# Per-group loading of the fixed stack rows, later storing of the last batch's parts, and reordered second-half statistics in a fused attention and expert kernel

A Trainium2 kernel in raw Bass, reviewed for correctness before it was run.

## The reference

~~~python
import numpy as np
import jax
import jax.numpy as jnp
def _softmax(x, axis=-1):
    return jax.nn.softmax(x, axis=axis)
def _gelu(x):
    return jax.nn.gelu(x, approximate=True)
def _silu(x):
    return jax.nn.silu(x)
def _sigmoid(x):
    return jax.nn.sigmoid(x)
def _layernorm(x, axis=-1, eps=1e-05):
    m = jnp.mean(x, axis=axis, keepdims=True)
    v = jnp.var(x, axis=axis, keepdims=True)
    return (x - m) / jnp.sqrt(v + eps)
def _scatter_add(tgt, idx, src, axis=0):
    return tgt.at[idx].add(src)
def _segment_sum(src, seg, n):
    return jax.ops.segment_sum(src, seg, n)
kernel_name = 'mk_recurrent_d1_jaxref_r8_885042'
def setup_inputs(seed: int=0):
    np.random.seed(seed)
    _w = jnp.asarray
    def _L0_attn_setup():
        import jax, jax.numpy as jnp
        import numpy as np
        NUM_HEADS = 16
        NUM_UNITS = 128
        NEG = -2.0 ** 32 + 1.0
        EPS = 1e-08
        def _attention(x, Wq, bq, Wk, bk, Wv, bv, gamma, beta):
            B, T, C = x.shape
            H = NUM_HEADS
            U = NUM_UNITS
            dh = U // H
            Q = jax.nn.relu(x @ Wq + bq)
            K = jax.nn.relu(x @ Wk + bk)
            V = jax.nn.relu(x @ Wv + bv)
            Qh = Q.reshape(B, T, H, dh)
            Kh = K.reshape(B, T, H, dh)
            Vh = V.reshape(B, T, H, dh)
            scores = jnp.einsum('bqhd,bkhd->bhqk', Qh, Kh) / np.sqrt(dh)
            key_mask = jnp.sign(jnp.abs(jnp.sum(x, axis=-1)))
            scores = jnp.where(key_mask[:, None, None, :] == 0, NEG, scores)
            tril = jnp.tril(jnp.ones((T, T), dtype=scores.dtype))
            scores = jnp.where(tril[None, None, :, :] == 0, NEG, scores)
            attn = jax.nn.softmax(scores, axis=-1)
            query_mask = jnp.sign(jnp.abs(jnp.sum(x, axis=-1)))
            attn = attn * query_mask[:, None, :, None]
            out = jnp.einsum('bhqk,bkhd->bqhd', attn, Vh).reshape(B, T, U)
            out = out + x
            mean = jnp.mean(out, axis=-1, keepdims=True)
            var = jnp.mean((out - mean) ** 2, axis=-1, keepdims=True)
            normalized = (out - mean) / jnp.sqrt(var + EPS)
            return gamma * normalized + beta
        key = jax.random.key(seed)
        ks = jax.random.split(key, 8)
        B, T, C = (2, 256, 128)
        U = NUM_UNITS
        x = jax.random.normal(ks[0], (B, T, C), dtype=jnp.float32)
        s = 1.0 / np.sqrt(C)
        Wq = jax.random.normal(ks[1], (C, U), dtype=jnp.float32) * s
        Wk = jax.random.normal(ks[2], (C, U), dtype=jnp.float32) * s
        Wv = jax.random.normal(ks[3], (C, U), dtype=jnp.float32) * s
        bq = jnp.zeros((U,), dtype=jnp.float32)
        bk = jnp.zeros((U,), dtype=jnp.float32)
        bv = jnp.zeros((U,), dtype=jnp.float32)
        gamma = jnp.ones((U,), dtype=jnp.float32)
        beta = jnp.zeros((U,), dtype=jnp.float32)
        return {'x': x, 'Wq': Wq, 'bq': bq, 'Wk': Wk, 'bk': bk, 'Wv': Wv, 'bv': bv, 'gamma': gamma, 'beta': beta}
    _L0_attn_in = _L0_attn_setup()
    def _L0_ffn_setup():
        import jax, jax.numpy as jnp
        import numpy as np
        MICRO_BATCHES = 2
        TOP_K = 2
        NUM_EXPERTS = 8
        B, S, D = (4, 512, 128)
        H = 4 * D
        key = jax.random.key(seed)
        ks = jax.random.split(key, 8)
        s = 0.02
        return {'x': jax.random.normal(ks[0], (B, S, D), jnp.float32), 'ln_scale': jnp.ones((D,), jnp.float32), 'ln_bias': jnp.zeros((D,), jnp.float32), 'attn_w': jax.random.normal(ks[1], (D, D), jnp.float32) * s, 'attn_b': jnp.zeros((D,), jnp.float32), 'gate_w': jax.random.normal(ks[2], (NUM_EXPERTS, D), jnp.float32) * s, 'w1': jax.random.normal(ks[3], (NUM_EXPERTS, D, H), jnp.float32) * s, 'b1': jnp.zeros((NUM_EXPERTS, H), jnp.float32), 'w2': jax.random.normal(ks[4], (NUM_EXPERTS, H, D), jnp.float32) * s, 'b2': jnp.zeros((NUM_EXPERTS, D), jnp.float32), 'next_w': jax.random.normal(ks[5], (D, D), jnp.float32) * s, 'next_b': jnp.zeros((D,), jnp.float32)}
    _L0_ffn_in = _L0_ffn_setup()
    _d = {'L0_attn_x': _L0_attn_in['x'], 'L0_attn_Wq': _L0_attn_in['Wq'], 'L0_attn_bq': _L0_attn_in['bq'], 'L0_attn_Wk': _L0_attn_in['Wk'], 'L0_attn_bk': _L0_attn_in['bk'], 'L0_attn_Wv': _L0_attn_in['Wv'], 'L0_attn_bv': _L0_attn_in['bv'], 'L0_attn_gamma': _L0_attn_in['gamma'], 'L0_attn_beta': _L0_attn_in['beta'], 'L0_ffn_ln_scale': _L0_ffn_in['ln_scale'], 'L0_ffn_ln_bias': _L0_ffn_in['ln_bias'], 'L0_ffn_attn_w': _L0_ffn_in['attn_w'], 'L0_ffn_attn_b': _L0_ffn_in['attn_b'], 'L0_ffn_gate_w': _L0_ffn_in['gate_w'], 'L0_ffn_w1': _L0_ffn_in['w1'], 'L0_ffn_b1': _L0_ffn_in['b1'], 'L0_ffn_w2': _L0_ffn_in['w2'], 'L0_ffn_b2': _L0_ffn_in['b2'], 'L0_ffn_next_w': _L0_ffn_in['next_w'], 'L0_ffn_next_b': _L0_ffn_in['next_b']}
    _x0 = _d['L0_attn_x']
    _d['L0_attn_x'] = jax.random.normal(jax.random.fold_in(jax.random.key(seed), 1), (8, 512, 128), dtype=_x0.dtype)
    del _x0
    return _d
def reference(L0_attn_x, L0_attn_Wq, L0_attn_bq, L0_attn_Wk, L0_attn_bk, L0_attn_Wv, L0_attn_bv, L0_attn_gamma, L0_attn_beta, L0_ffn_ln_scale, L0_ffn_ln_bias, L0_ffn_attn_w, L0_ffn_attn_b, L0_ffn_gate_w, L0_ffn_w1, L0_ffn_b1, L0_ffn_w2, L0_ffn_b2, L0_ffn_next_w, L0_ffn_next_b):
    def _L0_attn_ref(x, Wq, bq, Wk, bk, Wv, bv, gamma, beta):
        import jax, jax.numpy as jnp
        import numpy as np
        NUM_HEADS = 16
        NUM_UNITS = 128
        NEG = -2.0 ** 32 + 1.0
        EPS = 1e-08
        def _attention(x, Wq, bq, Wk, bk, Wv, bv, gamma, beta):
            B, T, C = x.shape
            H = NUM_HEADS
            U = NUM_UNITS
            dh = U // H
            Q = jax.nn.relu(x @ Wq + bq)
            K = jax.nn.relu(x @ Wk + bk)
            V = jax.nn.relu(x @ Wv + bv)
            Qh = Q.reshape(B, T, H, dh)
            Kh = K.reshape(B, T, H, dh)
            Vh = V.reshape(B, T, H, dh)
            scores = jnp.einsum('bqhd,bkhd->bhqk', Qh, Kh) / np.sqrt(dh)
            key_mask = jnp.sign(jnp.abs(jnp.sum(x, axis=-1)))
            scores = jnp.where(key_mask[:, None, None, :] == 0, NEG, scores)
            tril = jnp.tril(jnp.ones((T, T), dtype=scores.dtype))
            scores = jnp.where(tril[None, None, :, :] == 0, NEG, scores)
            attn = jax.nn.softmax(scores, axis=-1)
            query_mask = jnp.sign(jnp.abs(jnp.sum(x, axis=-1)))
            attn = attn * query_mask[:, None, :, None]
            out = jnp.einsum('bhqk,bkhd->bqhd', attn, Vh).reshape(B, T, U)
            out = out + x
            mean = jnp.mean(out, axis=-1, keepdims=True)
            var = jnp.mean((out - mean) ** 2, axis=-1, keepdims=True)
            normalized = (out - mean) / jnp.sqrt(var + EPS)
            return gamma * normalized + beta
        return _attention(x, Wq, bq, Wk, bk, Wv, bv, gamma, beta)
    def _L0_ffn_ref(x, ln_scale, ln_bias, attn_w, attn_b, gate_w, w1, b1, w2, b2, next_w, next_b):
        import jax, jax.numpy as jnp
        import numpy as np
        MICRO_BATCHES = 2
        TOP_K = 2
        NUM_EXPERTS = 8
        B, S, D = (4, 512, 128)
        H = 4 * D
        b, s, d = x.shape
        flat = x.reshape(b * s, d)
        mu = jnp.mean(flat, axis=-1, keepdims=True)
        var = jnp.mean((flat - mu) ** 2, axis=-1, keepdims=True)
        xn = (flat - mu) * jax.lax.rsqrt(var + 1e-05) * ln_scale + ln_bias
        x_attn = xn @ attn_w.T + attn_b + flat
        logits = x_attn @ gate_w.T
        _vals, _idx = jax.lax.top_k(logits, TOP_K)
        e = w1.shape[0]
        n = b * s // (MICRO_BATCHES * e)
        xe = x_attn.reshape(MICRO_BATCHES, e, n, d)
        h = jax.nn.gelu(jnp.einsum('mend,edh->menh', xe, w1) + b1[None, :, None, :], approximate=False)
        eo = jnp.einsum('menh,ehd->mend', h, w2) + b2[None, :, None, :]
        eo = eo.reshape(b * s, d)
        out = jax.nn.gelu(eo @ next_w.T + next_b, approximate=False)
        return out.reshape(b, s, d)
    x = L0_attn_x
    xn = _layernorm(x, axis=-1)
    s = _L0_attn_ref(xn, L0_attn_Wq, L0_attn_bq, L0_attn_Wk, L0_attn_bk, L0_attn_Wv, L0_attn_bv, L0_attn_gamma, L0_attn_beta)
    g = _silu(_L0_ffn_ref(xn, L0_ffn_ln_scale, L0_ffn_ln_bias, L0_ffn_attn_w, L0_ffn_attn_b, L0_ffn_gate_w, L0_ffn_w1, L0_ffn_b1, L0_ffn_w2, L0_ffn_b2, L0_ffn_next_w, L0_ffn_next_b))
    x = x + s * g
    return x
_drawn_inputs = setup_inputs
def setup_inputs(seed=0):
    import zlib
    import numpy as np
    out = dict(_drawn_inputs(seed))
    spreads = {'L0_attn_bq': (0.0, 0.8),
     'L0_attn_bk': (0.0, 0.8),
     'L0_attn_bv': (0.0, 0.8),
     'L0_attn_gamma': (1.0, 0.6),
     'L0_attn_beta': (0.0, 0.8),
     'L0_ffn_ln_scale': (1.0, 0.6),
     'L0_ffn_ln_bias': (0.0, 0.8),
     'L0_ffn_attn_b': (0.0, 0.8),
     'L0_ffn_b1': (0.0, 0.8),
     'L0_ffn_b2': (0.0, 0.8),
     'L0_ffn_next_b': (0.0, 0.8)}
    factors = {'L0_attn_Wq': 8.0,
     'L0_attn_Wk': 8.0,
     'L0_attn_Wv': 8.0,
     'L0_ffn_attn_w': 8.0,
     'L0_ffn_w1': 8.0,
     'L0_ffn_w2': 8.0,
     'L0_ffn_next_w': 7.827}
    for name, (base, spread) in spreads.items():
        noise = np.random.default_rng([zlib.crc32(name.encode()), seed]).standard_normal(out[name].shape)
        drawn = base * np.exp(spread * noise) if base else spread * noise
        out[name] = jnp.asarray(drawn.astype(out[name].dtype))
    for name, factor in factors.items():
        out[name] = (out[name] * factor).astype(out[name].dtype)
    return out
~~~

## The kernel before

This version passed the check below.

Parts that the change does not touch are left out, as marked.

~~~python
from contextlib import ExitStack
import concourse.bass as bass
from concourse import mybir
F32 = mybir.dt.float32
BF16 = mybir.dt.bfloat16
I32 = mybir.dt.int32
ALU = mybir.AluOpType
ACT = mybir.ActivationFunctionType
AX = mybir.AxisListType
P = 128
B, T, C = 8, 512, 128
HEADS, DH = 16, 8
E, HID = 8, 512
MB = 2
NT = B * T // P
TB = T // P
STEPS = B // MB
MT = NT // MB
LOADS = ((0, 2 * TB), (2 * TB, 2 * TB), (4 * TB, NT - 4 * TB))
GROUPS = ((0, 4 * TB), (4 * TB, 2 * TB), (6 * TB, 2 * TB))
FIRST = {t0 // TB: k for k, (t0, n) in enumerate(GROUPS)}
EC = T // 2
HC = HID // P
G = 4
NG = HEADS // G
PARTS = 3
VW = DH + 1
SPLIT = PARTS * PARTS * DH
MROW = SPLIT
LIVE = MROW + 1 + PARTS
BLOCK = 3
BAR_ROWS = 48
STACK = LIVE + BAR_ROWS
assert BAR_ROWS * BLOCK >= P and STACK <= P
QROWS = PARTS * DH + 1 + PARTS
BAR_KEYS = (0.0, 2.0 ** -37, 2.0 ** 13, 2.0 ** 63)
BAR_QUERIES = (-2.0 ** 62, -2.0 ** 12, -2.0 ** -38)
STORES = (PARTS + 1, 2 * PARTS - 1)
BIG = 2.0 ** 100
HELD = 22
LATE_ROWS = {2: 6, 5: 8}
IDLE_PRODUCTS = 8
SCALE = float(DH) ** -0.5
RSQRT_SEED = 0x5F3759DF
TOP12 = -4096
class Tokens:
    def __init__(self, eng):
        self.eng, self.counts = eng, {}
    def next(self, sem, n=1):
        key = id(sem)
        count = self.counts.get(key, (sem, 0))[1] + n
        self.counts[key] = (sem, count)
        return count
    def settle(self):
        for sem, count in self.counts.values():
            self.eng.sem_inc(sem, -count)
# ... lines 57 to 77 left out
def build_program(nc, ctx, x, wq, wk, wv, wattn, wnext, w1, w2, cols, rows, out):
    def sb(name, shape, dt=F32, where=ctx):
        return where.enter_context(nc.sbuf_tensor(name, shape, dt))
    def sem(name):
        return ctx.enter_context(nc.semaphore(name))
    x_tiles = x.rearrange("b (n p) c -> p (b n) c", p=P)
    out_tiles = out.rearrange("b (n p) c -> p (b n) c", p=P)
    q_dram = nc.dram_tensor("q_scratch", (B, QROWS, HEADS, T), BF16, kind="Internal").ap()
    k_dram = nc.dram_tensor("k_scratch", (B, 2 * PARTS - 1, DH, HEADS, T), BF16, kind="Internal").ap()
    mask_dram = nc.dram_tensor("mask_scratch", (NT, P), BF16, kind="Internal").ap()
    x_all = sb("x_all", [P, NT, C])
    xn_all = sb("xn_all", [P, NT, C])
    gate_all = sb("gate_all", [P, NT, C])
    v_all = sb("v_all", [P, NT, HEADS * VW])
    zero_all = sb("zero_all", [P, NT])
    live_all = sb("live_all", [P, NT])
    ones_b = sb("ones_b", [PARTS, T], BF16)
    ident = sb("ident", [P, P])
    ident_b = sb("ident_b", [P, P], BF16)
    bar_q = sb("bar_q", [BAR_ROWS, T], BF16)
    bar_k = sb("bar_k", [BAR_ROWS, T], BF16)
    q_fixed = sb("q_fixed", [HEADS, 1 + PARTS, T], BF16)
    rows_sb = sb("rows_sb", [P, 4, C])
    half = sb("half", [P, 2, C])
    UNIT_DMAS = 16 * (2 * PARTS + 1)
    w1_room, w2_room = sb("w1_room", [P, E * HID]), sb("w2_room", [P, E * HC * C])
    assert NG * G * T == 2 * E * HID == 2 * E * HC * C
    w1_sb = w1_room[:, :].rearrange("p (e h) -> p e h", e=E)
    w2_sb = w2_room[:, :].rearrange("p (e j d) -> p e j d", e=E, j=HC)
    def stack_of(room):
        return room[:, :].bitcast(BF16).rearrange("p (g h t) -> p g h t", g=NG, h=G)
    q_own, k_own = sb("q_own", [P, E * HID]), sb("k_own", [P, E * HID])
    qx, kx = [stack_of(q_own), stack_of(w1_room)], [stack_of(k_own), stack_of(w2_room)]
    stack_in = [[sem(f"stack_in{par}_{g}") for g in range(NG)] for par in range(2)]
    mask_in = sem("first_mask_in")
    fixed_in = [sem("fixed_in_even"), sem("fixed_in_odd")]
    banks = ctx.enter_context(nc.psum_tensor("banks", [P, 8, 512], F32))
    def load_queries(sp, b, par, g):
        for r in range(PARTS):
            n = QROWS if r == PARTS - 1 else PARTS * DH
            src = q_dram[bass.ds(b, 1), 0:n, G * g:G * g + G, :].rearrange("b r h t -> (b r) (h t)")
            sp.dma_start(qx[par][PARTS * DH * r:PARTS * DH * r + n, g].rearrange("p h t -> p (h t)"),
                         src).then_inc(stack_in[par][g], 16)
    def load_keys(sp, b, par, g):
        for r in range(PARTS):
            src = k_dram[bass.ds(b, 1), r:r + PARTS, :, G * g:G * g + G, :].rearrange("b p d h t -> (b p d) (h t)")
            sp.dma_start(kx[par][PARTS * DH * r:PARTS * DH * (r + 1), g].rearrange("p h t -> p (h t)"),
                         src).then_inc(stack_in[par][g], 16)
    def load_mask(sp, b, par, g, done):
        src = mask_dram[bass.ds(b * TB, TB), :].rearrange("n t -> (n t)")
        sp.dma_start(kx[par][MROW:MROW + 1, g],
                     src.unsqueeze(0).unsqueeze(0).broadcast_to([1, G, T])).then_inc(done, 16)
    def load_fixed(sp, par):
        sp.dma_start(kx[par][MROW + 1:LIVE].rearrange("p g h t -> p (g h) t"),
                     ones_b[:, :].unsqueeze(1).broadcast_to([PARTS, HEADS, T])).then_inc(fixed_in[par], 16)
        for stack, bar in ((kx[par], bar_k), (qx[par], bar_q)):
            sp.dma_start(stack[LIVE:STACK].rearrange("p g h t -> p (g h) t"),
                         bar[:, :].unsqueeze(1).broadcast_to([BAR_ROWS, HEADS, T])).then_inc(fixed_in[par], 16)
    SLOTS, RING = 4, 3
    S0, ST0, OT = 0, SLOTS, SLOTS + RING
    with ExitStack() as one:
        def s1(name, shape, dt=F32):
            return sb(name, shape, dt, one)
        wq_sb, wk_sb, wv_sb = s1("wq_sb", [P, C]), s1("wk_sb", [P, C]), s1("wv_sb", [P, C])
        wattn_sb, wnext_sb = s1("wattn_sb", [P, C]), s1("wnext_sb", [P, C])
        cols_sb = s1("cols_sb", [P, cols.shape[1]])
        bq, bk, ln_scale, ln_bias, attn_b = (cols_sb[:, k:k + 1] for k in range(5))
        b2 = [cols_sb[:, 5 + e:6 + e] for e in range(E)]
        b1 = [[cols_sb[:, 5 + E + HC * e + j:6 + E + HC * e + j] for j in range(HC)] for e in range(E)]
        ones_p = s1("ones_p", [P, P], BF16)
        bias_rest = s1("bias_rest", [P, 2, C])
        bias_part = s1("bias_part", [P, PARTS, 2, C], BF16)
        bias_rows = s1("bias_rows", [P, 2, C], BF16)
        s16, s8, s4 = s1("s16", [P, NT, 16]), s1("s8", [P, NT, 2, 4]), s1("s4", [P, NT, 4])
# ... lines 152 to 168 left out
        maskT = s1("maskT", [NT, P], BF16)
        parts = s1("parts", [P, 2, 2, PARTS, T], BF16)
        TRX, TRL, QB, KB, VB, XB, H0B = range(7)
        x_in = [sem(f"x_in{k}") for k in range(len(LOADS))]
        rows_in, bias_ready = sem("rows_in"), sem("bias_ready")
        pool_self = sem("pool_self")
# ... lines 175 to 195 left out
        mean, var, a, v2, y, y2, t, t2, s, sh, sl, r, nr, rem, t3 = (small[:, k, :] for k in range(15))
        def store_parts(sp, i, o):
            for k in range((PARTS, 2 * PARTS - 1)[o]):
                part = k_dram[i:i + 1, k] if o == 1 else q_dram[i:i + 1, DH * k:DH * k + DH]
                dst = part.rearrange("b d h t -> (b h) d t")
                sp.dma_start(dst, parts[:, i % 2, o, k % PARTS, :]).then_inc(parts_out[i % 2][o], 16)
            if o == 0:
                sp.dma_start(q_dram[i, PARTS * DH:QROWS].rearrange("r h t -> h r t"),
                             q_fixed[:, :, :]).then_inc(parts_out[i % 2][0], 16)
        with nc.Block() as block:
            @block.sync
            def _(sp):
                for k, (t0, n) in enumerate(LOADS):
                    sp.dma_start(x_all[:, t0:t0 + n, :], x_tiles[:, t0:t0 + n, :]).then_inc(x_in[k], 16)
                    if k == 0:
                        sp.dma_start(rows_sb[:, :, :],
                                     rows.unsqueeze(0).broadcast_to([P, 4, C])).then_inc(rows_in, 16)
                    if k == 1:
                        for dst, src in ((wq_sb, wq), (wk_sb, wk), (wattn_sb, wattn), (wv_sb, wv), (wnext_sb, wnext)):
                            sp.dma_start(dst[:, :], src).then_inc(w_in, 16)
                        sp.dma_start(cols_sb[:, :], cols).then_inc(w_in, 16)
                sp.dma_start(w1_sb, w1.rearrange("e d h -> d e h")).then_inc(w_ffn_in, 16)
                sp.dma_start(w2_sb.rearrange("p e j d -> p (e j) d"),
                             w2.rearrange("e (j p) d -> p (e j) d", p=P)).then_inc(w_ffn_in, 16)
                tok = Tokens(sp)
                for i in range(B - 1):
                    sp.wait_ge(low_ready, tok.next(low_ready))
                    for o in range(2):
                        store_parts(sp, i, o)
                    if i == 1:
                        sp.wait_ge(bars_ready, 1)
                        load_fixed(sp, 0)
                    if 2 <= i < 2 + NG:
                        load_queries(sp, 0, 0, i - 2)
                        load_keys(sp, 0, 0, i - 2)
            @block.gpsimd
            def _(pool):
                pool.memset(ident[:, :], 0.0).then_inc(blank, 1)
                pool.memset(ident_b[:, :], 0.0).then_inc(blank, 1)
                pool.memset(ones_p[:, :], 1.0).then_inc(blank, 1)
                pool.memset(ones_b[:, :], 1.0).then_inc(blank, 1)
                pool.memset(bias_rows[:, :, :], 0.0).then_inc(blank, 1)
                pool.memset(q_fixed[:, :, :], 0.0).then_inc(blank, 1)
                pool.wait_ge(blank, 6)
                pool.memset(q_fixed[:, 0, :], 1.0).then_inc(blank, 1)
                for unit in (ident, ident_b):
                    pool.affine_select(out=unit[:, :], in_=unit[:, :], compare_op=ALU.not_equal, fill=1.0, base=0,
# ... lines 243 to 256 left out
                link(pool.tensor_tensor(bias_part[:, 2], bias_rest[:, :, :], bias_part[:, 1], ALU.subtract))
                for p in range(PARTS):
                    on_p = slice(32 * p, 32 * p + 1)
                    link(pool.tensor_copy(bias_rows[on_p, :, :], bias_part[on_p, p]))
                pool.sem_inc(bias_ready, 1)
                def below(bar, k, value, sign=1):
                    link(pool.affine_select(out=bar[:, 0:P], in_=bar[:, 0:P], compare_op=ALU.is_ge, fill=value,
                                            base=-k * sign, pattern=[[sign, P]], channel_multiplier=-BLOCK * sign))
                def bar_rows():
# ... lines 266 to 271 left out
                    below(bar_q, BLOCK - 1, 0.0, -1)
                    for bar in (bar_k, bar_q):
                        ins = pool.tensor_copy(bar[:, P:T].rearrange("p (n t) -> p n t", t=P),
                                               bar[:, 0:P].unsqueeze(1).broadcast_to([BAR_ROWS, TB - 1, P]))
                    link(ins)
                    pool.sem_inc(bars_ready, 1)
                bar_rows()
                tt = pool.tensor_tensor
                def second_roots(group):
                    at = slice(group[0], group[0] + group[1])
                    for _ in range(3):
                        link(tt(t2[:, at], y2[:, at], y2[:, at], ALU.mult))
                        link(tt(t2[:, at], t2[:, at], v2[:, at], ALU.mult))
                        link(pool.tensor_scalar(t2[:, at], t2[:, at], -0.5, 1.5, ALU.mult, ALU.add))
                        link(tt(y2[:, at], y2[:, at], t2[:, at], ALU.mult))
                    if group == GROUPS[0]:
                        pool.wait_ge(root_done, 1)
                    link(tt(y2[:, at], y2[:, at], s[:, at], ALU.mult))
                def halves(x, hi, lo, u, w):
# ... lines 291 to 293 left out
                    link(tt(lo, x, hi, ALU.subtract))
                def first_roots(tok, group):
                    at = slice(group[0], group[0] + group[1])
                    a_, y_, t_, u_, s_, sh_, sl_, rem_ = (v[:, at] for v in (a, y, t, t3, s, sh, sl, rem))
# ... lines 298 to 314 left out
                    link(tt(s_, s_, t_, ALU.add))
                def root_halves(group):
                    at = slice(group[0], group[0] + group[1])
                    halves(s[:, at], sh[:, at], sl[:, at], t[:, at], t3[:, at])
                    pool.sem_inc(roots_ready, 1)
                def totals(tok, i):
                    at = slice(TB * i, TB * i + TB)
                    pool.wait_ge(lanes_ready, tok.next(lanes_ready))
                    v = s16[:, at, :].rearrange("p n (a b l) -> p n a b l", a=2, b=2)
# ... lines 324 to 332 left out
                for i in range(B):
                    if i == 0:
                        pool.wait_ge(seeds_ready, tok.next(seeds_ready))
                    if i in FIRST:
                        second_roots(GROUPS[FIRST[i]])
                    totals(tok, i)
                    if i == 2:
                        root_halves(GROUPS[1])
                    if i == 5:
                        root_halves(GROUPS[2])
                    if i == 1:
                        first_roots(tok, GROUPS[1])
                    if i == 4:
                        first_roots(tok, GROUPS[2])
                pool.wait_ge(maskT_ready, 1)
                pool.dma_start(mask_dram, maskT[:, :]).then_inc(mask_out, 16)
                pool.wait_ge(mask_out, 16)
                for g in range(NG):
                    load_mask(pool, 0, 0, g, mask_in)
                pool.wait_ge(mask_in, 16 * NG)
                for g in range(NG):
                    pool.sem_inc(stack_in[0][g], 16)
                pool.sem_inc(blank, -10)
            @block.vector
            def _(dve):
                chain = [0]
                def link(ins):
                    chain[0] += 1
                    ins.then_inc(dve_self, 1)
                    dve.wait_ge(dve_self, chain[0])
                tt = dve.tensor_tensor
                def means(group):
                    at = slice(group[0], group[0] + group[1])
                    xg = x_all[:, at, :]
                    row_sum(link, dve, mean[:, at], s16[:, at, :], s8[:, at, :, :], s4[:, at, :], s2[:, at, :], xg)
                    link(dve.tensor_scalar(mean[:, at], mean[:, at], 1.0 / C, None, ALU.mult))
                def variances(group):
                    t0, n = group
                    at = slice(t0, t0 + n)
                    xg = x_all[:, at, :]
                    link(tt(cen[:, at, :], xg, mean[:, at].unsqueeze(2).broadcast_to([P, n, C]), ALU.subtract))
                    link(tt(work[:, at, :], cen[:, at, :], cen[:, at, :], ALU.mult))
                    link(dve.tensor_reduce(win[:, at, :], work[:, at, :].rearrange("p n (w k) -> p n w k", k=32),
                                           AX.X, ALU.add))
                    link(tt(var[:, at], win[:, at, 0], win[:, at, 1], ALU.add))
                    link(tt(var[:, at], var[:, at], win[:, at, 2], ALU.add))
                    link(tt(var[:, at], var[:, at], win[:, at, 3], ALU.add))
                    link(dve.tensor_scalar(a[:, at], var[:, at], 1.0 / C, 1e-5, ALU.mult, ALU.add))
                    link(dve.tensor_scalar(v2[:, at], var[:, at], (1.0 + 1e-5) / C, 1e-5 * 1e-5, ALU.mult, ALU.add))
                def seeds(group):
                    at = slice(group[0], group[0] + group[1])
                    both, bits, first = small[:, 2:4, at], small[:, 6:8, at], small[:, 4:6, at]
                    link(dve.tensor_scalar(bits.bitcast(I32), both.bitcast(I32), 1, None, ALU.logical_shift_right))
                    link(dve.tensor_scalar(first.bitcast(I32), bits.bitcast(I32), -1, RSQRT_SEED, ALU.mult, ALU.add))
                    dve.sem_inc(seeds_ready, 1)
                def roots(group):
                    at = slice(group[0], group[0] + group[1])
                    a_, y_, t_, s_, sh_, sl_, r_, nr_, rem_ = (v[:, at] for v in (a, y, t, s, sh, sl, r, nr, rem))
                    seeds(group)
                    for _ in range(3):
                        link(tt(t_, y_, y_, ALU.mult))
# ... lines 394 to 411 left out
                    dve.sem_inc(root_done, 1)
                def inverses(tok, group):
                    at = slice(group[0], group[0] + group[1])
                    dve.wait_ge(roots_ready, tok.next(roots_ready))
                    link(dve.reciprocal(r[:, at], s[:, at]))
                    link(dve.tensor_scalar(nr[:, at], r[:, at], -1.0, None, ALU.mult))
                def quotients(i):
                    tiles = slice(TB * i, TB * i + TB)
                    cu, wu = cen[:, tiles, :], work[:, tiles, :]
                    link(tt(quo[:, :, :], cu, r[:, tiles].unsqueeze(2).broadcast_to([P, TB, C]), ALU.mult))
                    link(dve.tensor_scalar(qhi[:, :, :].bitcast(I32), quo[:, :, :].bitcast(I32), TOP12, None, ALU.bitwise_and))
                    link(tt(qlo[:, :, :], quo[:, :, :], qhi[:, :, :], ALU.subtract))
# ... lines 424 to 433 left out
                def sums(i):
                    tiles = slice(TB * i, TB * i + TB)
                    dve.tensor_reduce(s16[:, tiles, :], xn_all[:, tiles, :].rearrange("p n (k l) -> p n l k", l=16),
                                      AX.X, ALU.add).then_inc(lanes_ready, 1)
                def masks():
                    dve.wait_ge(sums_ready, B)
                    link(dve.tensor_scalar(zero_all[:, :], rem[:, :], 0.0, None, ALU.is_equal))
                    link(dve.tensor_scalar(live_all[:, :], zero_all[:, :], -1.0, 1.0, ALU.mult, ALU.add))
                    dve.tensor_scalar(mask_b[:, :], zero_all[:, :], -BIG, None, ALU.mult).then_inc(mask_ready, 1)
                def rests(tok, i):
                    dve.wait_ge(split_ready, tok.next(split_ready, 2))
                    tt(rest[:, :, :], full[:, :, :], parts[:, i % 2, :, 0, :], ALU.subtract).then_inc(rest_ready, 1)
                    dve.wait_ge(rest_ready, i + 1)
                def lows(tok, i):
                    dve.wait_ge(mid_ready, tok.next(mid_ready))
                    tt(parts[:, i % 2, :, 2, :], rest[:, :, :], parts[:, i % 2, :, 1, :],
                       ALU.subtract).then_inc(low_ready, 1)
                    dve.wait_ge(low_ready, i + 1)
                def statistics(group):
                    means(group)
                    variances(group)
                    seeds(group)
                tok = Tokens(dve)
                dve.wait_ge(x_in[0], 16)
                means(LOADS[0])
                variances(LOADS[0])
                dve.wait_ge(x_in[1], 16)
                means(LOADS[1])
                variances(LOADS[1])
                roots(GROUPS[0])
                for i in range(B):
                    if i in FIRST and i > 0:
                        inverses(tok, GROUPS[FIRST[i]])
                    quotients(i)
                    sums(i)
                    if i > 1:
                        lows(tok, i - 2)
                    if i > 0:
                        rests(tok, i - 1)
                    if i == 1:
                        dve.wait_ge(x_in[2], 16)
                        statistics(GROUPS[1])
                    if i == 4:
                        statistics(GROUPS[2])
                masks()
                lows(tok, B - 2)
                rests(tok, B - 1)
                lows(tok, B - 1)
                link(dve.memset(banks[:, OT, :], 0.0))
                dve.wait_ge(rows_in, 16)
                link(dve.tensor_scalar(half[:, :, :], rows_sb[:, 2:4, :], 0.5, None, ALU.mult))
            @block.scalar
            def _(act):
                act.wait_ge(w_in, 16 * 6)
                act.wait_ge(consts, 1)
                act.sem_inc(vb_free, 1)
                for s in range(2):
                    act.sem_inc(parts_out[s][0], 16 * STORES[0])
                    act.sem_inc(parts_out[s][1], 16 * STORES[1])
# ... lines 493 to 527 left out
                def values_out(tok, i):
                    act.wait_ge(v_done, tok.next(v_done))
                    at = slice(TB * i, TB * i + TB)
                    act.activation(v_all[:, at, :].rearrange("p n (h w) -> p n h w", w=VW)[:, :, :, 0:DH],
                                   banks[:, VB, :].rearrange("p (n h d) -> p n h d", n=TB, d=DH),
# ... lines 533 to 663 left out
    with ExitStack() as two:
        def s2b(name, shape, dt=F32):
            return sb(name, shape, dt, two)
        SCHUNKS = ([(3, (h,)) for h in range(G)] + [(2, (h,)) for h in range(G)]
                   + [(1, (0, 1)), (1, (2, 3)), (0, tuple(range(G)))])
        KCHUNKS = ([((0, (h,)),) for h in range(G)] + [((2, (0, 1)),), ((2, (2, 3)),)]
                   + [((1, (h,)), (3, (h,))) for h in range(G)])
        NS, NK = len(SCHUNKS), len(KCHUNKS)
        EARLY, LATE = ((0, 2), 6), ((1, 3), NK)
        KPLACE = {}
# ... lines 674 to 680 left out
        UNITS = B * NG
# ... lines 682 to 686 left out
        VP = 2 * VW
        vg = s2b("vg", [P, NG, TB, G, VP])
        pt = s2b("pt", [P, NK * T])
        mx = s2b("mx", [P, 2, G, TB])
        mneg = s2b("mneg", [P, 2, G * TB])
        mparts = s2b("mparts", [P, 2, P], BF16)
        mT = s2b("mT", [PARTS * G * TB, 2, P], BF16)
        ots = s2b("ots", [P, T])
        rec = s2b("rec", [P, TB, G, 2])
# ... lines 696 to 716 left out
        with nc.Block() as block:
            @block.sync
            def _(sp):
                def maxima(tok, par, g):
                    sp.wait_ge(mT_ready, tok.next(mT_ready))
                    sp.dma_start(qx[par][MROW + 1:LIVE, g].rearrange("p h (n t) -> p (h n) t", t=P),
                                 mT[:, g % 2, :]).then_inc(mrow_in[g % 2], 16)
                def load(b, par, g):
                    load_queries(sp, b, par, g)
                    load_keys(sp, b, par, g)
                    load_mask(sp, b, par, g, stack_in[par][g])
                def batch(tok, b):
                    par, last = b % 2, b == B - 1
                    if b == B - 3:
                        for s in range(2):
                            for o in range(2):
                                sp.wait_ge(parts_out[s][o], 16 * STORES[o] * (B // 2 + 1))
                    for g in range(NG):
                        if g < NG - 1:
                            maxima(tok, par, g + 1)
                        elif not last:
                            maxima(tok, 1 - par, 0)
                        if not last:
                            load(b + 1, 1 - par, g)
                        if g == 0 and b >= 2:
                            store(tok, b - 2)
                    if last:
                        store(tok, b - 1)
                        for k in range(0, TB, 2):
                            sp.wait_ge(half_out, k // 2 + 1)
                            sp.dma_start(out_tiles[:, b * TB + k:b * TB + k + 2, :],
                                         mixed[:, k:k + 2, :]).then_inc(out_stored, 16)
                        sp.wait_ge(out_stored, 16 * (B - 1) + 32)
                def store(tok, b):
                    sp.wait_ge(out_ready, tok.next(out_ready))
                    sp.dma_start(out_tiles[:, bass.ds(b * TB, TB), :], mixed[:, :, :]).then_inc(out_stored, 16)
                tok = Tokens(sp)
                sp.wait_ge(low_ready, B)
                for o in range(2):
                    store_parts(sp, B - 1, o)
                sp.wait_ge(w2_done, B)
                load_fixed(sp, 1)
                maxima(tok, 0, 0)
                for b in range(B):
                    batch(tok, b)
            @block.gpsimd
            def _(pool):
                tt = pool.tensor_tensor
                chain = [0]
                def link(ins):
                    chain[0] += 1
                    ins.then_inc(pool_self, 1)
                    pool.wait_ge(pool_self, chain[0])
                def maxima(u):
                    pool.wait_ge(s_free, released(u))
                    part = [mparts[:, u % 2, G * TB * p:G * TB * (p + 1)] for p in range(PARTS)]
                    link(pool.tensor_scalar(mneg[:, 0], mx[:, u % 2].rearrange("p h n -> p (h n)"), -1.0, None, ALU.mult))
                    link(pool.tensor_copy(part[0], mneg[:, 0]))
# ... lines 775 to 781 left out
                def normalise(tok):
                    var, y = seed[:, 0], seed[:, 1]
                    pool.wait_ge(stats_ready, tok.next(stats_ready))
                    for _ in range(3):
# ... lines 786 to 788 left out
                        link(tt(y, y, newton[:, :], ALU.mult))
                    link(tt(mix[:, 0], res[:, :, :], aggr[:, :, 0:1].broadcast_to([P, TB, C]), ALU.subtract))
                    link(tt(mix[:, 1], mix[:, 0], y.unsqueeze(2).broadcast_to([P, TB, C]), ALU.mult))
                    pool.sem_inc(res_free, 1)
                def gate_in(tok, b):
# ... lines 794 to 797 left out
                def scaled():
                    link(tt(mix[:, 0], mix[:, 1], half[:, 0:1, :].broadcast_to([P, TB, C]), ALU.mult))
                    link(tt(mix[:, 1], mix[:, 0], half[:, 1:2, :].broadcast_to([P, TB, C]), ALU.add))
                def mix_out(b):
                    at = bass.ds(b * TB, TB)
# ... lines 803 to 807 left out
                def last_factors(tok, b):
                    at = bass.ds(b * TB, TB)
                    link(tt(mix[:, 1], gate[:, :, :], half[:, 1:2, :].broadcast_to([P, TB, C]), ALU.mult))
                    link(tt(mix[:, 1], mix[:, 1], x_all[:, at, :], ALU.add))
                    link(tt(mix[:, 0], gate[:, :, :], half[:, 0:1, :].broadcast_to([P, TB, C]), ALU.mult))
                    pool.wait_ge(out_stored, 16 * b)
                    pool.sem_inc(factors_ready, 1)
                def batch(tok, b):
                    first, last = b == 0, b == B - 1
                    for g in range(NG):
                        if not (last and g >= NG - 2):
                            maxima(NG * b + g + 2)
# ... lines 820 to 980 left out
            def _(pe):
# ... lines 982 to 991 left out
                def chunk(tok, par, u, c):
                    q, heads = SCHUNKS[c]
                    g, w = u % NG, P * (q + 1)
                    by = par if u < NG else 1 - par
                    bank = slot(tok)
                    for i, h in enumerate(heads):
                        o = banks[:, bank, w * i:w * i + w]
                        if q > 0:
                            mm(o[:, 0:w - P], qx[by][0:LIVE, g, h, P * q:P * q + P], kx[by][0:LIVE, g, h, 0:w - P],
                               start=True, stop=True)
                        ins = mm(o[:, w - P:w], qx[by][0:STACK, g, h, P * q:P * q + P],
                                 kx[by][0:STACK, g, h, w - P:w], start=True, stop=True)
                    ins.then_inc(s_done, 1)
                def maxima(tok, u):
# ... lines 1006 to 1008 left out
                def keys(tok, par, g, j):
                    bank, at = place(tok), 0
                    for k, heads in KCHUNKS[j]:
                        n = T - P * k
                        for h in heads:
                            o = banks[:, bank, at:at + n]
                            if k < TB - 1:
                                mm(o[:, P:n], kx[par][0:LIVE, g, h, P * k:P * k + P],
                                   qx[par][0:LIVE, g, h, P * k + P:T], start=True, stop=True)
                            ins = mm(o[:, 0:P], kx[par][0:STACK, g, h, P * k:P * k + P],
                                     qx[par][0:STACK, g, h, P * k:P * k + P], start=True, stop=True)
                            at += n
                    ins.then_inc(st_done, 1)
                def values(u, part):
                    g = u % NG
                    blocks, behind = part
                    pe.wait_ge(exp_done, shown(u, behind - 1))
                    for k in blocks:
                        n = T - P * k
                        for h in range(G):
                            ins = mm(banks[32 * h:32 * h + VP, OT, P * k:T], vg[:, g, k, h, :],
                                     pt[:, KPLACE[k, h]:KPLACE[k, h] + n], start=(k == 0 and g % 2 == 0),
                                     stop=(k == TB - 1 and g % 2 == 1), skip_group_check=True)
                    ins.then_inc(early_free if part is EARLY else late_free if g % 2 == 0 else ot_done, 1)
                def outputs(tok):
                    bank = slot(tok)
                    pe.wait_ge(ots_ready, tok.next(ots_ready))
                    for k in range(TB):
                        ins = pe.transpose(banks[:, bank, P * k:P * k + P], ots[:, P * k:P * k + P], ident[:, :])
                    ins.then_inc(otr_done, 1)
                def batch(tok, b):
                    par, first, last = b % 2, b == 0, b == B - 1
                    for g in range(NG):
                        u = NG * b + g
                        ahead = u + 2 < UNITS
                        pe.wait_ge(mrow_in[g % 2], tok.next(mrow_in[g % 2], 16))
                        if ahead:
                            if first and g == 2:
                                pe.wait_ge(fixed_in[1], 48)
                            loaded = stack_in[par if g + 2 < NG else 1 - par][(g + 2) % NG]
                            pe.wait_ge(loaded, tok.next(loaded, UNIT_DMAS))
                            chunk(tok, par, g + 2, 0)
                        keys(tok, par, g, 0)
                        keys(tok, par, g, 1)
                        if ahead:
                            chunk(tok, par, g + 2, 1)
                        keys(tok, par, g, 2)
                        if ahead:
                            chunk(tok, par, g + 2, 2)
                        keys(tok, par, g, 3)
                        if ahead:
                            chunk(tok, par, g + 2, 3)
                        if u > 0:
                            values(u - 1, LATE)
# ... lines 1063 to 1070 left out
                        if ahead:
                            chunk(tok, par, g + 2, 6)
                        if g % 2 == 0 and u > 0:
                            outputs(tok)
                        keys(tok, par, g, 6)
                        if ahead:
                            chunk(tok, par, g + 2, 7)
                            chunk(tok, par, g + 2, 8)
                        keys(tok, par, g, 7)
                        if ahead:
                            chunk(tok, par, g + 2, 9)
                        keys(tok, par, g, 8)
                        values(u, EARLY)
                        keys(tok, par, g, 9)
                        if ahead:
                            chunk(tok, par, g + 2, 10)
                    if last:
                        values(UNITS - 1, LATE)
                        outputs(tok)
                pe.wait_ge(fixed_in[0], 48)
                tok = Tokens(pe)
                for u in range(2):
                    pe.wait_ge(stack_in[0][u], tok.next(stack_in[0][u], UNIT_DMAS))
                    for c in range(NS):
                        chunk(tok, 0, u, c)
                        mm(banks[:, ST0 + RING - 1, :], qx[0][0:LIVE, u, 0, 0:P], kx[0][0:LIVE, u, 0, :],
                           start=True, stop=True)
                        if (u, c) == (1, 5):
                            maxima(tok, 0)
                for b in range(B):
                    batch(tok, b)
_COLS = ["L0_attn_bq", "L0_attn_bk", "L0_ffn_ln_scale", "L0_ffn_ln_bias", "L0_ffn_attn_b"]
_ROWS = ["L0_attn_bv", "L0_ffn_next_b", "L0_attn_gamma", "L0_attn_beta"]
def kernel(**inputs):
    import numpy as np
# ... lines 1106 to 1109 left out
    arrays = {
# ... lines 1111 to 1113 left out
        "w1": a["L0_ffn_w1"], "w2": a["L0_ffn_w2"],
        "cols": np.concatenate([np.stack([a[k] for k in _COLS]), a["L0_ffn_b2"], b1]).T,
        "rows": np.stack([a[k] for k in _ROWS]),
    }
    nc = bacc.Bacc("TRN2", target_bir_lowering=False, num_devices=1)
    maps, args = {}, []
    for name, v in arrays.items():
        v = np.ascontiguousarray(v)
        maps[f"in_{name}_dram"] = v
        args.append(nc.dram_tensor(f"in_{name}_dram", v.shape, mybir.dt.from_np(v.dtype), kind="ExternalInput").ap())
    args.append(nc.dram_tensor("out_0_dram", (B, T, C), F32, kind="ExternalOutput").ap())
# ... lines 1125 to 1128 left out
~~~

## The change

The change removes serial work around the seam between the two stages. The constant rows of the score stacks (ones and bar rows) are loaded one head group at a time, so the odd stacks fill just ahead of the units that use them. The last batch's key parts are stored after the first loads of stage two have been issued. The statistics of the last tile group are split so that centring runs one batch earlier on the vector engine, and one entry of `LATE_ROWS` is dropped.

~~~diff
--- before.py
+++ after.py
@@ -37,9 +37,9 @@
 BAR_QUERIES = (-2.0 ** 62, -2.0 ** 12, -2.0 ** -38)
 STORES = (PARTS + 1, 2 * PARTS - 1)
 BIG = 2.0 ** 100
 HELD = 22
-LATE_ROWS = {2: 6, 5: 8}
+LATE_ROWS = {2: 6}
 IDLE_PRODUCTS = 8
 SCALE = float(DH) ** -0.5
 RSQRT_SEED = 0x5F3759DF
 TOP12 = -4096
@@ -126,14 +126,14 @@
     def load_mask(sp, b, par, g, done):
         src = mask_dram[bass.ds(b * TB, TB), :].rearrange("n t -> (n t)")
         sp.dma_start(kx[par][MROW:MROW + 1, g],
                      src.unsqueeze(0).unsqueeze(0).broadcast_to([1, G, T])).then_inc(done, 16)
-    def load_fixed(sp, par):
-        sp.dma_start(kx[par][MROW + 1:LIVE].rearrange("p g h t -> p (g h) t"),
-                     ones_b[:, :].unsqueeze(1).broadcast_to([PARTS, HEADS, T])).then_inc(fixed_in[par], 16)
+    def load_fixed(sp, par, g):
+        sp.dma_start(kx[par][MROW + 1:LIVE, g],
+                     ones_b[:, :].unsqueeze(1).broadcast_to([PARTS, G, T])).then_inc(fixed_in[par], 16)
         for stack, bar in ((kx[par], bar_k), (qx[par], bar_q)):
-            sp.dma_start(stack[LIVE:STACK].rearrange("p g h t -> p (g h) t"),
-                         bar[:, :].unsqueeze(1).broadcast_to([BAR_ROWS, HEADS, T])).then_inc(fixed_in[par], 16)
+            sp.dma_start(stack[LIVE:STACK, g],
+                         bar[:, :].unsqueeze(1).broadcast_to([BAR_ROWS, G, T])).then_inc(fixed_in[par], 16)
     SLOTS, RING = 4, 3
     S0, ST0, OT = 0, SLOTS, SLOTS + RING
     with ExitStack() as one:
         def s1(name, shape, dt=F32):
@@ -223,9 +223,10 @@
                     for o in range(2):
                         store_parts(sp, i, o)
                     if i == 1:
                         sp.wait_ge(bars_ready, 1)
-                        load_fixed(sp, 0)
+                        for g in range(NG):
+                            load_fixed(sp, 0, g)
                     if 2 <= i < 2 + NG:
                         load_queries(sp, 0, 0, i - 2)
                         load_keys(sp, 0, 0, i - 2)
             @block.gpsimd
@@ -365,13 +366,15 @@
                     at = slice(group[0], group[0] + group[1])
                     xg = x_all[:, at, :]
                     row_sum(link, dve, mean[:, at], s16[:, at, :], s8[:, at, :, :], s4[:, at, :], s2[:, at, :], xg)
                     link(dve.tensor_scalar(mean[:, at], mean[:, at], 1.0 / C, None, ALU.mult))
-                def variances(group):
+                def centred(group):
                     t0, n = group
                     at = slice(t0, t0 + n)
                     xg = x_all[:, at, :]
                     link(tt(cen[:, at, :], xg, mean[:, at].unsqueeze(2).broadcast_to([P, n, C]), ALU.subtract))
+                def variances(group):
+                    at = slice(group[0], group[0] + group[1])
                     link(tt(work[:, at, :], cen[:, at, :], cen[:, at, :], ALU.mult))
                     link(dve.tensor_reduce(win[:, at, :], work[:, at, :].rearrange("p n (w k) -> p n w k", k=32),
                                            AX.X, ALU.add))
                     link(tt(var[:, at], win[:, at, 0], win[:, at, 1], ALU.add))
@@ -450,16 +453,19 @@
                        ALU.subtract).then_inc(low_ready, 1)
                     dve.wait_ge(low_ready, i + 1)
                 def statistics(group):
                     means(group)
+                    centred(group)
                     variances(group)
                     seeds(group)
                 tok = Tokens(dve)
                 dve.wait_ge(x_in[0], 16)
                 means(LOADS[0])
+                centred(LOADS[0])
                 variances(LOADS[0])
                 dve.wait_ge(x_in[1], 16)
                 means(LOADS[1])
+                centred(LOADS[1])
                 variances(LOADS[1])
                 roots(GROUPS[0])
                 for i in range(B):
                     if i in FIRST and i > 0:
@@ -467,15 +473,19 @@
                     quotients(i)
                     sums(i)
                     if i > 1:
                         lows(tok, i - 2)
+                    if i == 3:
+                        means(GROUPS[2])
+                        centred(GROUPS[2])
+                    if i == 4:
+                        variances(GROUPS[2])
+                        seeds(GROUPS[2])
                     if i > 0:
                         rests(tok, i - 1)
                     if i == 1:
                         dve.wait_ge(x_in[2], 16)
                         statistics(GROUPS[1])
-                    if i == 4:
-                        statistics(GROUPS[2])
                 masks()
                 lows(tok, B - 2)
                 rests(tok, B - 1)
                 lows(tok, B - 1)
@@ -736,9 +746,13 @@
                             maxima(tok, par, g + 1)
                         elif not last:
                             maxima(tok, 1 - par, 0)
                         if not last:
+                            if b == 0:
+                                load_fixed(sp, 1, g)
                             load(b + 1, 1 - par, g)
+                            if (b, g) == (0, 1):
+                                store_parts(sp, B - 1, 1)
                         if g == 0 and b >= 2:
                             store(tok, b - 2)
                     if last:
                         store(tok, b - 1)
@@ -751,12 +765,10 @@
                     sp.wait_ge(out_ready, tok.next(out_ready))
                     sp.dma_start(out_tiles[:, bass.ds(b * TB, TB), :], mixed[:, :, :]).then_inc(out_stored, 16)
                 tok = Tokens(sp)
                 sp.wait_ge(low_ready, B)
-                for o in range(2):
-                    store_parts(sp, B - 1, o)
                 sp.wait_ge(w2_done, B)
-                load_fixed(sp, 1)
+                store_parts(sp, B - 1, 0)
                 maxima(tok, 0, 0)
                 for b in range(B):
                     batch(tok, b)
             @block.gpsimd
@@ -1042,10 +1054,10 @@
                         u = NG * b + g
                         ahead = u + 2 < UNITS
                         pe.wait_ge(mrow_in[g % 2], tok.next(mrow_in[g % 2], 16))
                         if ahead:
-                            if first and g == 2:
-                                pe.wait_ge(fixed_in[1], 48)
+                            if first and g + 2 >= NG:
+                                pe.wait_ge(fixed_in[1], 48 * (g + 3 - NG))
                             loaded = stack_in[par if g + 2 < NG else 1 - par][(g + 2) % NG]
                             pe.wait_ge(loaded, tok.next(loaded, UNIT_DMAS))
                             chunk(tok, par, g + 2, 0)
                         keys(tok, par, g, 0)
@@ -1086,9 +1098,9 @@
                             chunk(tok, par, g + 2, 10)
                     if last:
                         values(UNITS - 1, LATE)
                         outputs(tok)
-                pe.wait_ge(fixed_in[0], 48)
+                pe.wait_ge(fixed_in[0], 48 * NG)
                 tok = Tokens(pe)
                 for u in range(2):
                     pe.wait_ge(stack_in[0][u], tok.next(stack_in[0][u], UNIT_DMAS))
                     for c in range(NS):
~~~

## The check

The check is the build for the chip, then a run in the instruction-level simulator with its race detector on. The run must end, and the outputs must be finite and agree with the reference within bounds. The ways it can end:

A. it passes
B. a data race: two accesses to the same memory (SBUF, PSUM or DRAM) that nothing orders, a PSUM bank conflict among them
C. a semaphore race: a wait that different increments can meet, or an increment or clear that is not ordered with a wait and can change what the wait sees
D. deadlock or hang: instructions wait on each other for ever, whether the build finds the cycle, the simulator stops, or the run times out
E. NaN or inf turns up in an output or on the way
F. wrong values: finite, but they differ from the reference by more than the check allows
G. a read of memory that was never written or still holds another tile's data, or an access out of bounds
H. the build refuses the kernel: no space, an operand or instruction that the hardware rules do not allow, or a check of the builder such as low-precision accumulation
I. the chip stops the program with an error

## The review, before the run

**1. `fixed_in[1]`, the place that deserves the least trust.**
- Before, three DMAs raised it to 48 and PE waited once for 48, the full total.
- Now `load_fixed(sp, 1, g)` runs four times, three DMAs each. The total is 192 on one semaphore.
- PE waits only under `if first and g + 2 >= NG`, for `48 * (g + 3 - NG)`. That is 48 at g=2 (unit 4) and 96 at g=3 (unit 5).

*Can 48 be met by the wrong increments?*
- SP issues `load_fixed(1, 0)`, `load(1, 1, 0)`, then `maxima(tok, 0, 2)`, then `load_fixed(1, 1)`. The only wait between the two fixed loads is on `mT_ready` for unit 2, which does not depend on `fixed_in[1]`.
- PE reaches its wait for 48 after `mrow_in[0]` for unit 2. That DMA is issued just before `load_fixed(1, 1)`.
- So up to six DMAs can be in flight on one semaphore when PE asks for 48. Partial completions of group 1 can stand in for a missing share of group 0.
- The Trainium skill's DMA page says that two in-flight DMAs sharing a semaphore can pass a partial wait early, and that completion is not FIFO per issuing engine.
- The wait for 96 has the same fault, because nothing in SP holds group 2's load behind it.
- The visible DMA semaphores elsewhere avoid this: `x_in[k]`, `stack_in[par][g]`, `mrow_in[g % 2]` and `parts_out[s][o]` are separate, and `w_in` and `mask_in` are waited for in total.

*Groups 2 and 3 of the odd stack.*
- Units 6 and 7 are chunked at b=1, g=0 and g=1, where `first` is False. PE never waits for 144 or 192.
- Those chunks read `kx[1][0:STACK, g]` and `qx[1][0:STACK, g]`, whose rows from `MROW + 1` up come partly from `load_fixed(1, 2)` and `load_fixed(1, 3)`.
- The only load wait is `stack_in[1][g]` at 112, which counts the three query, three key and one mask DMAs. Though issued later on the same queue, they do not prove that all the fixed rows have landed.
- This is an unordered write and read. It comes later than the ambiguous wait.

**2. `fixed_in[0]`.** Four calls of three DMAs give 192, and PE waits for `48 * NG` = 192 before any chunk. Safe.

**3. Room reuse.** `load_fixed(sp, 1, g)` writes `w1_room` and `w2_room`. It still follows `sp.wait_ge(w2_done, B)`. Safe.

**4. The last parts.**
- `store_parts(sp, B - 1, 1)` now runs at (b, g) = (0, 1), after `low_ready` reached B, so the data is ready.
- The counts in `parts_out` are unchanged, and SP still waits for `16 * STORES[o] * (B // 2 + 1)` at b=5, before loading batch 6.
- `parts` belongs to the stage-one scope, so a longer read could overlap a stage-two buffer. A stage-two wait on `parts_out` could also block SP. The hidden lines leave a small risk either way.

**5. Vector statistics.**
- `means(GROUPS[2])` and `centred(GROUPS[2])` at i=3 follow the wait on `x_in[2]` at i=1.
- They touch tiles 24 to 31. `quotients` and `sums` at that point touch tiles 12 to 15.
- `variances` and `seeds` stay at i=4, so `seeds_ready` still rises in group order and Pool's `first_roots(tok, GROUPS[2])` finds it. The number of linked instructions is the same. Safe.

**6. Shapes.** `kx[par][MROW + 1:LIVE, g]` is [3, 4, 512] against a [3, 4, 512] broadcast, and the bar rows are [48, 4, 512] on both sides. Safe.

**7. `LATE_ROWS`.** Its use is not visible. Most batches already have no entry, so a missing key should be an ordinary path.

**8. Numerics.** The arithmetic does not change.

The detector should meet the ambiguous wait on unit 4 before the unordered reads of units 6 and 7.

A 11%, B 27%, C 52%, D 5%, E 1%, F 1%, G 2%, H 1%, I 0%.

Forecast: C.

## The result

The version failed with a semaphore race.

~~~text
SemaphoreRace: PE (I-5039) waits for semaphore $110 fixed_in_odd >= 48, which can be met by SP (I-1879) (incremented it to 16), SP (I-1880) (incremented it to 32), SP (I-1881) (incremented it to 48) and also by SP (I-1891) (incremented it to 64), SP (I-1892) (incremented it to 80), SP (I-1893) (incremented it to 96): on hardware the wait may pass after either.
~~~

## The repair

A later version passed the same check. Against the failing version:

~~~diff
--- before.py
+++ after.py
@@ -104,41 +104,41 @@
     assert NG * G * T == 2 * E * HID == 2 * E * HC * C
     w1_sb = w1_room[:, :].rearrange("p (e h) -> p e h", e=E)
     w2_sb = w2_room[:, :].rearrange("p (e j d) -> p e j d", e=E, j=HC)
     def stack_of(room):
         return room[:, :].bitcast(BF16).rearrange("p (g h t) -> p g h t", g=NG, h=G)
     q_own, k_own = sb("q_own", [P, E * HID]), sb("k_own", [P, E * HID])
     qx, kx = [stack_of(q_own), stack_of(w1_room)], [stack_of(k_own), stack_of(w2_room)]
     stack_in = [[sem(f"stack_in{par}_{g}") for g in range(NG)] for par in range(2)]
     mask_in = sem("first_mask_in")
-    fixed_in = [sem("fixed_in_even"), sem("fixed_in_odd")]
+    fixed_in = [[sem(f"fixed_in{par}_{g}") for g in range(NG)] for par in range(2)]
     banks = ctx.enter_context(nc.psum_tensor("banks", [P, 8, 512], F32))
     def load_queries(sp, b, par, g):
         for r in range(PARTS):
             n = QROWS if r == PARTS - 1 else PARTS * DH
             src = q_dram[bass.ds(b, 1), 0:n, G * g:G * g + G, :].rearrange("b r h t -> (b r) (h t)")
             sp.dma_start(qx[par][PARTS * DH * r:PARTS * DH * r + n, g].rearrange("p h t -> p (h t)"),
                          src).then_inc(stack_in[par][g], 16)
     def load_keys(sp, b, par, g):
         for r in range(PARTS):
             src = k_dram[bass.ds(b, 1), r:r + PARTS, :, G * g:G * g + G, :].rearrange("b p d h t -> (b p d) (h t)")
             sp.dma_start(kx[par][PARTS * DH * r:PARTS * DH * (r + 1), g].rearrange("p h t -> p (h t)"),
                          src).then_inc(stack_in[par][g], 16)
     def load_mask(sp, b, par, g, done):
         src = mask_dram[bass.ds(b * TB, TB), :].rearrange("n t -> (n t)")
         sp.dma_start(kx[par][MROW:MROW + 1, g],
                      src.unsqueeze(0).unsqueeze(0).broadcast_to([1, G, T])).then_inc(done, 16)
     def load_fixed(sp, par, g):
         sp.dma_start(kx[par][MROW + 1:LIVE, g],
-                     ones_b[:, :].unsqueeze(1).broadcast_to([PARTS, G, T])).then_inc(fixed_in[par], 16)
+                     ones_b[:, :].unsqueeze(1).broadcast_to([PARTS, G, T])).then_inc(fixed_in[par][g], 16)
         for stack, bar in ((kx[par], bar_k), (qx[par], bar_q)):
             sp.dma_start(stack[LIVE:STACK, g],
-                         bar[:, :].unsqueeze(1).broadcast_to([BAR_ROWS, G, T])).then_inc(fixed_in[par], 16)
+                         bar[:, :].unsqueeze(1).broadcast_to([BAR_ROWS, G, T])).then_inc(fixed_in[par][g], 16)
     SLOTS, RING = 4, 3
     S0, ST0, OT = 0, SLOTS, SLOTS + RING
     with ExitStack() as one:
         def s1(name, shape, dt=F32):
             return sb(name, shape, dt, one)
         wq_sb, wk_sb, wv_sb = s1("wq_sb", [P, C]), s1("wk_sb", [P, C]), s1("wv_sb", [P, C])
         wattn_sb, wnext_sb = s1("wattn_sb", [P, C]), s1("wnext_sb", [P, C])
         cols_sb = s1("cols_sb", [P, cols.shape[1]])
         bq, bk, ln_scale, ln_bias, attn_b = (cols_sb[:, k:k + 1] for k in range(5))
@@ -1049,20 +1049,20 @@
                         ins = pe.transpose(banks[:, bank, P * k:P * k + P], ots[:, P * k:P * k + P], ident[:, :])
                     ins.then_inc(otr_done, 1)
                 def batch(tok, b):
                     par, first, last = b % 2, b == 0, b == B - 1
                     for g in range(NG):
                         u = NG * b + g
                         ahead = u + 2 < UNITS
                         pe.wait_ge(mrow_in[g % 2], tok.next(mrow_in[g % 2], 16))
                         if ahead:
-                            if first and g + 2 >= NG:
-                                pe.wait_ge(fixed_in[1], 48 * (g + 3 - NG))
+                            if u + 2 < 2 * NG:
+                                pe.wait_ge(fixed_in[(u + 2) // NG][(u + 2) % NG], 48)
                             loaded = stack_in[par if g + 2 < NG else 1 - par][(g + 2) % NG]
                             pe.wait_ge(loaded, tok.next(loaded, UNIT_DMAS))
                             chunk(tok, par, g + 2, 0)
                         keys(tok, par, g, 0)
                         keys(tok, par, g, 1)
                         if ahead:
                             chunk(tok, par, g + 2, 1)
                         keys(tok, par, g, 2)
                         if ahead:
@@ -1093,21 +1093,21 @@
                             chunk(tok, par, g + 2, 9)
                         keys(tok, par, g, 8)
                         values(u, EARLY)
                         keys(tok, par, g, 9)
                         if ahead:
                             chunk(tok, par, g + 2, 10)
                     if last:
                         values(UNITS - 1, LATE)
                         outputs(tok)
-                pe.wait_ge(fixed_in[0], 48 * NG)
                 tok = Tokens(pe)
                 for u in range(2):
+                    pe.wait_ge(fixed_in[0][u], 48)
                     pe.wait_ge(stack_in[0][u], tok.next(stack_in[0][u], UNIT_DMAS))
                     for c in range(NS):
                         chunk(tok, 0, u, c)
                         mm(banks[:, ST0 + RING - 1, :], qx[0][0:LIVE, u, 0, 0:P], kx[0][0:LIVE, u, 0, :],
                            start=True, stop=True)
                         if (u, c) == (1, 5):
                             maxima(tok, 0)
                 for b in range(B):
                     batch(tok, b)
~~~

## Why

**The fault.** `load_fixed(sp, par, g)` now loads one head group per call, but its three DMAs still end in `.then_inc(fixed_in[par], 16)`. Stage two calls it for the odd stack at b=0 under `if b == 0:`, once for each of four groups. One semaphore therefore climbs to 192 in four steps of 48.

PE asks for part of that total: `pe.wait_ge(fixed_in[1], 48 * (g + 3 - NG))`, with NG = 4. At g=2 the value is 48 and at g=3 it is 96. Before the change three DMAs raised the semaphore to 48 and PE waited for 48, the full total, so only one set of increments could meet the wait.

**Order of events.**
- At g=0 SP issues group 0's three fixed DMAs, then the seven DMAs of `load(1, 1, 0)`.
- At g=1 SP runs `maxima(tok, par, 2)`: it waits on `mT_ready` for unit 2 and issues one DMA. Then it issues group 1's three fixed DMAs.
- At g=2 PE waits first on `mrow_in[0]` for unit 2, then on `fixed_in[1]` for 48.

No wait makes SP hold group 1 until PE has passed 48, or until group 0 has landed. The message lists exactly these six increments: 16, 32, 48 are group 0's call and 64, 80, 96 are group 1's. The waiting PE instruction is the one at g=2, since only that trip gives 48. Completions from group 1 can fill in for missing ones of group 0.

Groups 2 and 3 are not listed. That fits SP's next `mT_ready` wait, for unit 3, depending on PE work that follows the wait for 48. The lines that place that PE work are left out, so this is inferred.

**The repair.**
- `fixed_in = [[sem(f"fixed_in{par}_{g}") ...` and the two `.then_inc(fixed_in[par][g], 16)` give each parity and group its own semaphore. In the code shown each gets three DMAs, 48 in all.
- `pe.wait_ge(fixed_in[(u + 2) // NG][(u + 2) % NG], 48)` waits for that full total. No other group can contribute. This cures the race rather than hiding it: the wait now means that this group's fixed rows have landed.
- The guard `if u + 2 < 2 * NG` covers units 2 to 7. The failing version had no wait on `fixed_in[1]` for units 6 and 7, because `first` is false by then. That gap is closed as well.
- In the prologue `pe.wait_ge(fixed_in[0][u], 48)` replaces `pe.wait_ge(fixed_in[0], 48 * NG)`. The old wait asked for the full 192 and was sound. It changes because the semaphore was split, and it also lets PE start on unit 0 before the other groups have landed.

The repair does not touch the moved `store_parts`, the vector statistics or `LATE_ROWS`. They remain in the version that passed, so they had no part in this failure.

**Not settled.** The message printed names only the wait for 48. Whether the checker would next have reported the wait for 96, or the reads of units 6 and 7, is not run. By the code, the wait for 96 has the same shape, with group 2's load free to be in flight, and the reads of units 6 and 7 have no wait that shows their fixed rows landed.

## On a chip

Yes, it could do harm: the Trainium skill, page "DMA: Bandwidth & Descriptors", says that with two DMAs in flight on one semaphore a wait can pass before the first has fully landed, because the other's early engine completions fill the count. Unit 4's score products would then read ones or bar rows not yet written into the old weight rooms, and give wrong scores with nothing shown that would report it. No chip run is shown, and group 0 is issued well before it is used, so how often this would happen is unknown.

## The review in hindsight

The forecast was right in letter and place. The deciding step was to ask which increments can meet a partial count: "Partial completions of group 1 can stand in for a missing share of group 0." It rested on two counts, 192 in total against waits for 48 and 96, and on SP's order between the two `load_fixed` calls. The tool's six increments are the "six DMAs" that the review predicted.

The review said that the `mT_ready` wait for unit 2 "does not depend on `fixed_in[1]`" without quoting the code that raises it. The result bears this out, since the checker found group 1 free to run ahead.

The review also reported the missing waits for units 6 and 7. The repair adds waits there, though no run shows the checker objecting to them. Its doubts over the moved `store_parts` and `LATE_ROWS` are closed for this check by the later version, which keeps both and passes.

## What to carry to other kernels

When one bulk DMA is cut into pieces, look at the semaphore as well as the addresses: a wait for the full total still needs every piece, if nothing else raises the semaphore, but a wait for part of it becomes ambiguous as soon as the next piece can be in flight before the earlier one has landed. Give each piece that is awaited separately its own semaphore, or make the issuer hold the next piece until the earlier wait has passed. Then list every consumer of every piece and find its wait, including consumers in later trips where a guard such as `first` has gone false.
